# A change to a kernel

A Trainium2 kernel in raw Bass. Each change is traced through the code before it is run; then its result is given, and at the end why.

## The inputs

From the reference program:

~~~python
kernel_name = 'mk_adaln_d1_jaxref_r4_66eb12'
_drawn_inputs = setup_inputs
def setup_inputs(seed: int=0):
    np.random.seed(seed)
    _w = jnp.asarray
    def _L0_attn_setup():
        import jax, jax.numpy as jnp
        import numpy as np
        D_MODEL = 256
        N_HEADS = 16
        TOP_FACTOR = 5
        key = jax.random.key(seed)
        ks = jax.random.split(key, 9)
        B, L, D = (2, 1024, D_MODEL)
        s = 0.02
        return {'x': jax.random.normal(ks[0], (B, L, D), dtype=jnp.float32), 'Wq': jax.random.normal(ks[1], (D, D), dtype=jnp.float32) * s, 'bq': jnp.zeros((D,), dtype=jnp.float32), 'Wk': jax.random.normal(ks[2], (D, D), dtype=jnp.float32) * s, 'bk': jnp.zeros((D,), dtype=jnp.float32), 'Wv': jax.random.normal(ks[3], (D, D), dtype=jnp.float32) * s, 'bv': jnp.zeros((D,), dtype=jnp.float32), 'Wo': jax.random.normal(ks[4], (D, D), dtype=jnp.float32) * s, 'bo': jnp.zeros((D,), dtype=jnp.float32)}
    _L0_attn_in = _L0_attn_setup()
    def _L0_ffn_setup():
        import jax, jax.numpy as jnp
        import numpy as np
        H, F, E, TOPK = (256, 1024, 8, 2)
        B, S = (4, 256)
        key = jax.random.key(seed)
        ks = jax.random.split(key, 7)
        s_h = 1.0 / np.sqrt(H)
        s_f = 1.0 / np.sqrt(F)
        return {'x': jax.random.normal(ks[0], (B, S, H), dtype=jnp.float32), 'router_w': jax.random.uniform(ks[1], (H, E), jnp.float32, -s_h, s_h), 'router_b': jax.random.uniform(ks[2], (E,), jnp.float32, -s_h, s_h), 'w1': jax.random.uniform(ks[3], (E, H, F), jnp.float32, -s_h, s_h), 'b1': jax.random.uniform(ks[4], (E, F), jnp.float32, -s_h, s_h), 'w2': jax.random.uniform(ks[5], (E, F, H), jnp.float32, -s_f, s_f), 'b2': jax.random.uniform(ks[6], (E, H), jnp.float32, -s_f, s_f)}
    _L0_ffn_in = _L0_ffn_setup()
    _L0_c = _w((lambda *s: np.random.randn(*s).astype(np.float32) * 0.05)(2, 256))
    _L0_wmod = _w((lambda *s: np.random.randn(*s).astype(np.float32) * 0.05)(256, 6 * 256) * 256 ** (-0.5))
    _d = {'L0_attn_x': _L0_attn_in['x'], 'L0_attn_Wq': _L0_attn_in['Wq'], 'L0_attn_bq': _L0_attn_in['bq'], 'L0_attn_Wk': _L0_attn_in['Wk'], 'L0_attn_bk': _L0_attn_in['bk'], 'L0_attn_Wv': _L0_attn_in['Wv'], 'L0_attn_bv': _L0_attn_in['bv'], 'L0_attn_Wo': _L0_attn_in['Wo'], 'L0_attn_bo': _L0_attn_in['bo'], 'L0_ffn_router_w': _L0_ffn_in['router_w'], 'L0_ffn_router_b': _L0_ffn_in['router_b'], 'L0_ffn_w1': _L0_ffn_in['w1'], 'L0_ffn_b1': _L0_ffn_in['b1'], 'L0_ffn_w2': _L0_ffn_in['w2'], 'L0_ffn_b2': _L0_ffn_in['b2'], 'L0_c': _L0_c, 'L0_wmod': _L0_wmod}
    _x0 = _d['L0_attn_x']
    _d['L0_attn_x'] = jax.random.normal(jax.random.fold_in(jax.random.key(seed), 1), (2, 2048, 256), dtype=_x0.dtype)
    del _x0
    return _d
def setup_inputs(seed=0):
    import zlib
    import numpy as np
    out = dict(_drawn_inputs(seed))
    spreads = {'L0_attn_bq': (0.0, 0.8),
     'L0_attn_bk': (0.0, 2.0),
     'L0_attn_bv': (0.0, 0.8),
     'L0_attn_bo': (0.0, 0.321)}
    factors = {'L0_attn_Wq': 8.0,
     'L0_attn_Wk': 8.0,
     'L0_attn_Wv': 8.0,
     'L0_attn_Wo': 8.0,
     'L0_ffn_router_b': 6.604,
     'L0_ffn_b1': 26.458,
     'L0_ffn_b2': 8.0}
    for name, (base, spread) in spreads.items():
        noise = np.random.default_rng([zlib.crc32(name.encode()), seed]).standard_normal(out[name].shape)
        drawn = base * np.exp(spread * noise) if base else spread * noise
        out[name] = jnp.asarray(drawn.astype(out[name].dtype))
    for name, factor in factors.items():
        out[name] = (out[name] * factor).astype(out[name].dtype)
    return out
~~~

## The kernel

This version passes the check below. Parts that the changes do not touch are left out, as marked.

~~~python
from contextlib import ExitStack
import concourse.bass as bass
from concourse import mybir
F32 = mybir.dt.float32
BF16 = mybir.dt.bfloat16
F16 = mybir.dt.float16
I32 = mybir.dt.int32
U32 = mybir.dt.uint32
ALU = mybir.AluOpType
ACT = mybir.ActivationFunctionType
AX = mybir.AxisListType.X
P = 128
B, L, D = 2, 2048, 256
# ... lines 14 to 16 left out
TPB = L // P
NT = B * TPB
KD = D // P
TOP = L // 5
TOPE = TOP + TOP % 2
QT = -(-TOP // P)
# ... lines 23 to 28 left out
PARTS = 3
# ... lines 30 to 34 left out
E, F, TOPK = 8, 1024, 2
# ... lines 36 to 43 left out
TILES = WHOLE + UNITS // SUB
COLS = TILES * SUB
SPLIT = UNITS // SUB
ROWS = B * L
HW = D + TOPK
WSCALE = 256.0
def wait(eng, sem, value):
    if isinstance(value, int) and value <= 0:
        return
    eng.wait_ge(sem, value)
# ... lines 54 to 58 left out
    def sem(name):
        sems.append(nc.alloc_semaphore(f"{block}_{name}"))
        return sems[-1]
# ... lines 62 to 65 left out
def pipeline(eng, stages, trips=NT):
    lag = len(stages) - 1
    def step(q, c):
        for s, stage in enumerate(stages):
# ... lines 70 to 73 left out
    head = (lag + 6) // 4
# ... lines 75 to 80 left out
    for c in range(lag):
# ... lines 82 to 86 left out
def raw_of(io, i):
    e, c = divmod(i, PIECES)
# ... lines 89 to 93 left out
def weight_part(cst, i, part):
    e, c = divmod(i, PIECES)
    if c < 2:
        return cst["w1"][:, e, c, part, :]
    return cst["w2"][:, e, (c - 2) * FB // 2:(c - 1) * FB // 2, part, :]
class Chain:
    def __init__(self, eng, sem, base=0):
        self.eng, self.sem, self.base, self.n = eng, sem, base, 0
# ... lines 102 to 105 left out
def setup_block(nc, ctx, io, cst):
    with ExitStack() as own:
        sb, ps, sem = places(nc, own, "setup")
# ... lines 109 to 113 left out
        wt = sb("wt", [P, KD, 3 * D], F32)
        sat = sb("sat", [P, KD, B], F32)
        ca1 = sb("ca1", [P, KD, B], F32)
        satb = sb("satb", [P, KD, B, P], F32)
        bias = sb("bias", [P, 2 * D], F32)
        bkt = sb("bkt", [P, KD], F32)
        p_w = [ps(f"p_w{i}", [P, 512], F32) for i in range(3)]
        p_s = ps("p_s", [P, 2, KD, B], F32)
        p_bias = [ps(f"p_bias{b}", [P, 512], F32) for b in range(B)]
        p_bk = ps("p_bk", [P, KD, B], F32)
        c_here, scale_here, bias_here = sem("c_here"), sem("scale_here"), sem("bias_here")
# ... lines 125 to 130 stand in the diff
        wv = io["wmod"].rearrange("(k p) n -> p k n", p=P)
        with nc.Block() as block:
            @block.sync
            def _(sp):
# ... lines 135 to 143 left out
            def _(act):
                for i, w in enumerate(("Wq", "Wv", "Wk")):
                    act.dma_start(wnat[:, i, :, :], io[w].rearrange("(m p) i -> p m i", p=P)).then_inc(w_here[i], 16)
                for i, b in enumerate(("bq", "bv")):
                    act.dma_start(bias[:, i * D:(i + 1) * D], io[b].rearrange("(a n) -> a n", a=1).broadcast_to([P, D])).then_inc(bias_here, 16)
                with nc.allow_non_contiguous_dma(reason="256 elements of the bias of K"):
                    act.dma_start(bkt[:, :], io["bk"].rearrange("(k p) -> p k", p=P)).then_inc(bias_here, 16)
                act.wait_ge(c_here, 16 * KD)
                act.activation(c_exp[:, :], c_in[:, :], ACT.Exp, scale=-1.0).then_inc(exp_done, 1)
# ... lines 153 to 158 stand in the diff
                step = Chain(pool, g_step)
                pool.memset(cst["eps"][:, :], EPS).then_inc(const_done, 1)
                step(pool.memset(cst["ident"][:, :], 0.0))
                pool.affine_select(out=cst["ident"][:, :], in_=cst["ident"][:, :], compare_op=ALU.not_equal, fill=1.0,
# ... lines 163 to 175 left out
            def _(pe):
                pe.wait_ge(const_done, 3)
                for i in range(3):
# ... lines 179 to 183 left out
                    if i == 0:
                        pe.wait_ge(scale_here, 16)
                        pe.wait_ge(silu_done, 1)
                        for s in range(2):
                            for m in range(KD):
                                for k in range(KD):
                                    last = pe.matmul(p_s[:, s, m, :], wmod[:, k, s * D + m * P:s * D + (m + 1) * P], silu[:, k * B:(k + 1) * B], start=(k == 0), stop=(k == KD - 1))
                        last.then_inc(s_ps, 1)
                pe.wait_ge(satb_done, 1)
                pe.wait_ge(wt_done, 2)
                for b in range(B):
                    for k in range(KD):
                        last = pe.matmul(p_bias[b][:, :], satb[:, k, b, :], wt[:, k, 0:2 * D], start=(k == 0), stop=(k == KD - 1))
                    last.then_inc(bias_ps, 1)
                pe.wait_ge(wt_done, 3)
                for oc in range(KD):
                    for k in range(KD):
                        last = pe.matmul(p_bk[:, oc, :], wt[:, k, 2 * D + oc * P:2 * D + (oc + 1) * P], sat[:, k, :], start=(k == 0), stop=(k == KD - 1))
                last.then_inc(bk_ps, 1)
            @block.vector
            def _(dve):
                step = Chain(dve, v_step)
                dve.wait_ge(exp_done, 1)
                step(dve.tensor_scalar(c_den[:, :], c_exp[:, :], 1.0, None, ALU.add))
                step(dve.reciprocal(c_exp[:, :], c_den[:, :]))
                dve.tensor_tensor(silu[:, :], c_in[:, :], c_exp[:, :], ALU.mult).then_inc(silu_done, 1)
# ... lines 210 to 224 stand in the diff
                    dve.tensor_tensor(cst["biasb"][:, b, :], p_bias[b][:, :], bias[:, :], ALU.add)
                dve.wait_ge(bk_ps, 1)
                dve.tensor_tensor(cst["bkb"][:, :, :], p_bk[:, :, :], bkt[:, :].unsqueeze(2).broadcast_to([P, KD, B]), ALU.add)
def project_block(nc, ctx, io, cst):
    with ExitStack() as own:
        sb, ps, sem = places(nc, own, "project")
        R, BLK = 4, 4
        NB = NT // BLK
        st = sb("st", [P, BLK, 6], F32)
        mv = [sb(f"mv{i}", [P, BLK, 2], F32) for i in range(2)]
# ... lines 235 to 241 stand in the diff
        sq = [sb(f"sq{i}", [P, D], F32) for i in range(2)]
        yk = [sb(f"yk{i}", [P, 512], F32) for i in range(KD)]
        krest = [sb(f"krest{i}", [P, 512], F32) for i in range(KD)]
        k3 = [[sb(f"k3{i}{oc}", [P, PARTS, 512], BF16) for oc in range(KD)] for i in range(2)]
        sgn = sb("sgn", [P, B, D], F32)
        mag = sb("mag", [P, B, D], F32)
        p_h = [ps(f"p_h{i}", [P, 512], F32) for i in range(2)]
        p_qv = [ps(f"p_qv{i}", [P, 2 * D], F32) for i in range(2)]
        p_k = [ps(f"p_k{i}", [P, 512], F32) for i in range(KD)]
# ... lines 251 to 257 stand in the diff
            sem("k_ps"), sem("yk_done"), sem("kpart0_done"), sem("krest_done"), sem("kpart1_done"), sem("kpart2_done"))
        q_saved, k_saved = cst["q_saved"], cst["k_saved"]
        last_y, last_first, last_rest, last_second, last_third = (
            [sem(f"last_y{oc}") for oc in range(KD)], [sem(f"last_first{oc}") for oc in range(KD)], sem("last_rest"), sem("last_second"), sem("last_third"))
        x, mod, wtb, biasb, bkb = cst["x"], cst["mod"], cst["wtb"], cst["biasb"], cst["bkb"]
        q3v = io["q3_d"][0:B * L * H, :].rearrange("(t p h) w -> t p (h w)", p=P, h=H)
        def unrolled(stages):
            for step in range(NT + len(stages) - 1):
                for s, stage in enumerate(stages):
                    if stage is not None and 0 <= step - s < NT:
                        stage(step - s)
        def last_of_block(stage):
            return lambda t: stage(t // BLK) if t % BLK == BLK - 1 else None
        def save_parts(eng, j, oc):
            b, l0 = divmod(j * 512, L)
            n0 = b * H + oc * (P // HD)
            for r in range(PARTS):
                eng.dma_start(io["k3_d"][n0:n0 + P // HD, r, :, l0:l0 + 512], k3[j % 2][oc][:, r, :]).then_inc(k_saved[j % 2], 16)
        with nc.Block() as block:
            @block.sync
            def _(sp):
# ... lines 279 to 281 left out
                def save_k(j):
                    if j == NB - 1:
# ... lines 284 to 286 left out
                    for oc in range(KD):
                        sp.wait_ge(kpart2_done, KD * j + oc + 1)
                        save_parts(sp, j, oc)
                unrolled([None, None, None, None, None, None, None, None, save_q, None, None, last_of_block(save_k)])
            @block.vector
            def _(dve):
                def stats(j):
                    dve.wait_ge(cst["x_here"][j], 16)
                    for i in range(BLK):
                        last = dve.bn_stats(st[:, i, :], x[:, BLK * j + i, :])
                    last.then_inc(st_done, 1)
                    dve.wait_ge(st_done, j + 1)
                    for i in range(BLK):
                        last = dve.bn_aggr(mv[j % 2][:, i, :], st[:, i, :])
# ... lines 301 to 323 stand in the diff
                row = lambda j: mod[:, :, j * D:(j + 1) * D]
                FIX = 5
                def modulation(t):
# ... lines 327 to 329 left out
                    for at, j in ((FIX + 1, 0), (FIX + 5, 3)):
                        if t == at:
                            wait(dve, fixed, 1 if j else 0)
                            dve.tensor_scalar(sgn[:, :, :], row(j), 0.0, 2.0, ALU.is_ge, ALU.mult).then_inc(signs, 1)
                        if t == at + 1:
                            dve.scalar_tensor_tensor(out=mag[:, :, :], in0=row(j), scalar=-1.0, in1=row(j), op0=ALU.mult, op1=ALU.max).then_inc(sizes, 1)
                        if t == at + 2:
                            dve.wait_ge(signs, 1 + (j > 0))
                            dve.tensor_scalar(sgn[:, :, :], sgn[:, :, :], -1.0, None, ALU.add).then_inc(centred, 1)
                        if t == at + 3:
                            dve.wait_ge(sizes, 1 + (j > 0))
                            dve.wait_ge(centred, 1 + (j > 0))
# ... lines 342 to 354 stand in the diff
                        dve.wait_ge(last_first[oc], 1)
                        dve.tensor_tensor(krest[oc][:, :], yk[oc][:, :], k3[(NB - 1) % 2][oc][:, 0, :], ALU.subtract).then_inc(last_rest, 1)
                    for oc in range(KD):
                        dve.wait_ge(last_second, oc + 1)
                        dve.tensor_tensor(k3[(NB - 1) % 2][oc][:, 2, :], krest[oc][:, :], k3[(NB - 1) % 2][oc][:, 1, :], ALU.subtract).then_inc(last_third, 1)
                last_keys()
            @block.gpsimd
            def _(pool):
                def heads(a):
                    return a[:, :].rearrange("p (h d) -> p h d", h=H)
                def second(t):
                    pool.wait_ge(part0_done, t + 1)
                    wait(pool, part2_done, t - R + 1)
                    pool.tensor_tensor(heads(rest[t % R]), heads(y[t % R]), q3[t % 8][:, :, 1, :], ALU.subtract).then_inc(rest_done, 1)
                def third(t):
                    pool.wait_ge(part1_done, t + 1)
                    pool.tensor_tensor(q3[t % 8][:, :, 3, :], heads(rest[t % R]), q3[t % 8][:, :, 2, :], ALU.subtract).then_inc(part2_done, 1)
                def second_k(j):
                    for oc in range(KD if j < NB - 1 else 0):
                        pool.wait_ge(yk_done, KD * j + oc + 1)
                        pool.wait_ge(kpart0_done, KD * j + oc + 1)
                        wait(pool, kpart2_done, KD * (j - 1) + oc + 1)
                        pool.tensor_tensor(krest[oc][:, :], yk[oc][:, :], k3[j % 2][oc][:, 0, :], ALU.subtract).then_inc(krest_done, 1)
                def third_k(j):
                    for oc in range(KD if j < NB - 1 else 0):
                        pool.wait_ge(kpart1_done, KD * j + oc + 1)
                        pool.tensor_tensor(k3[j % 2][oc][:, 2, :], krest[oc][:, :], k3[j % 2][oc][:, 1, :], ALU.subtract).then_inc(kpart2_done, 1)
                unrolled([None, None, None, None, None, second, third, last_of_block(second_k), None, last_of_block(third_k)])
            @block.scalar
            def _(act):
                def deviation(j):
# ... lines 386 to 396 stand in the diff
                    act.wait_ge(y_done, t + 1)
                    wait(act, q_saved[t % 8], 16 * (t // 8))
                    act.activation(q3[t % 8][:, :, 0:2, :], y[t % R][:, :].rearrange("p (h d) -> p h d", h=H).unsqueeze(2).broadcast_to([P, H, 2, HD]), ACT.Copy).then_inc(part0_done, 1)
                    wait(act, norm_done, t - 1)
                    act.activation(sq[t % 2][:, :], y[t % R][:, :], ACT.Square).then_inc(sq_done, 1)
                def second(t):
                    act.wait_ge(rest_done, t + 1)
                    act.activation(q3[t % 8][:, :, 2, :], rest[t % R][:, :].rearrange("p (h d) -> p h d", h=H), ACT.Copy).then_inc(part1_done, 1)
                def first_k(j):
                    b = j * BLK // TPB
# ... lines 407 to 422 stand in the diff
                            act.wait_ge(last_rest, oc + 1)
                            act.activation(k3[j % 2][oc][:, 1, :], krest[oc][:, :], ACT.Copy).then_inc(last_second, 1)
                        act.wait_ge(last_third, KD)
                        save_parts(act, j, 1)
                        return
                    for oc in range(KD):
                        act.wait_ge(krest_done, KD * j + oc + 1)
                        act.activation(k3[j % 2][oc][:, 1, :], krest[oc][:, :], ACT.Copy).then_inc(kpart1_done, 1)
                deviation(0)
# ... lines 432 to 461 stand in the diff
                    b, c = divmod(i, 2)
                    wait(pe, mod_done, i - 1)
                    for k in range(KD):
                        last = pe.matmul(p_mod[i % 2][:, :], cst["silub"][:, k * B + b, :], cst["wmod"][:, k, (c + 1) * 512:(c + 2) * 512], start=(k == 0), stop=(k == KD - 1))
                    last.then_inc(mod_ps, 1)
                unrolled([None, turn_h, None, project, last_of_block(project_k)])
def select_block(nc, ctx, io, cst):
    with ExitStack() as own:
        sb, ps, sem = places(nc, own, "select")
# ... lines 471 to 483 left out
        cnt = sb("cnt", [P, 3], F16)
        tot = sb("tot", [P, 4], F32)
        room = sb("room", [P, 1], F32)
        same, before = cst["same"], cst["before"]
# ... lines 488 to 492 left out
        ramp = sb("ramp", [P, TPB * GH, SLOT_L], F16)
        token = sb("token", [P, TPB], F16)
# ... lines 495 to 513 left out
        WR = 4
        wraw = [half2[:, 2 * (WR + i) * WCH:2 * (WR + i + 1) * WCH].bitcast(F32) for i in range(WR)]
        w_here, whi_done, scaled_done, wlo_done = [sem(f"w_here{i}") for i in range(WR)], sem("whi_done"), sem("scaled_done"), sem("wlo_done")
        WFIRST, WLAST = 0, E * PIECES // 2
        W, CLEARS = D, 8
        attn = io["attn_d"][0:B * L * H, :].rearrange("r d -> (r d)").rearrange("(c p a w) -> c p a w", c=CLEARS, p=P, w=W)
        with nc.Block() as block:
            @block.sync
            def _(sp):
                for c in range(CLEARS):
                    sp.dma_start(attn[c], cst["zero"][:, 0:W].unsqueeze(1).broadcast_to([P, NT // CLEARS, W])).then_inc(cleared, 16)
                for i in range(8):
                    sp.wait_ge(cst["q_saved"][i], 16 * NT // 8)
                for i in range(2):
                    sp.wait_ge(cst["k_saved"][i], 16 * KD * PARTS * (NT // 4) // 2)
# ... lines 529 to 543 left out
            def _(pool):
# ... lines 545 to 563 left out
                for i in range(WFIRST, WLAST):
                    pool.wait_ge(scaled_done, i - WFIRST + 1)
                    pool.tensor_tensor(weight_part(cst, i, 1), raw_tile(wraw[i % WR], i), weight_part(cst, i, 0), ALU.subtract).then_inc(wlo_done, 1)
            @block.scalar
            def _(act):
                for i in range(WFIRST, WLAST):
                    act.wait_ge(w_here[i % WR], 16 * ((i - WFIRST) // WR + 1))
                    act.activation(weight_part(cst, i, 0), raw_tile(wraw[i % WR], i), ACT.Copy, scale=WSCALE).then_inc(whi_done, 1)
                    act.wait_ge(whi_done, i - WFIRST + 1)
                    act.activation(raw_tile(wraw[i % WR], i), raw_tile(wraw[i % WR], i), ACT.Copy, scale=WSCALE).then_inc(scaled_done, 1)
                act.wait_ge(lanes_ready, 1)
                for g in range(GN):
                    act.activation(lane1[:, g, :, :, :], lanef[:, :, g * GH:(g + 1) * GH].unsqueeze(3).broadcast_to([P, TPB, GH, SLOT_L]), ACT.Copy).then_inc(spread_done, 1)
# ... lines 577 to 677 left out
def attend_block(nc, ctx, io, cst):
    with ExitStack() as own:
        sb, ps, sem = places(nc, own, "attend")
# ... lines 681 to 731 left out
        with nc.Block() as block:
            @block.sync
            def _(sp):
                def load_k(n, u):
                    wait(sp, b_ps, TPB * (n - U + 1))
                    rows = io["k3_d"][bass.ds(n, 1)].rearrange("a r d l -> (a r d) l")
                    for at, count in STACK_K:
                        sp.dma_start(kt[u][at * HD:(at + count) * HD, :], rows[0:count * HD, :]).then_inc(k_here[u], 16)
                steps(sp, load_k)
            @block.gpsimd
            def _(pool):
# ... lines 743 to 760 left out
                def turn(n, at):
                    wait(pool, a_done, min(NA * (n + 1) + TURNS[at], NA * N))
# ... lines 763 to 853 left out
            def _(act):
                def queries(n, u):
                    act.wait_ge(q_ps, n + 1)
                    wait(act, b_ps, TPB * (n - U + 1))
                    act.activation(qt[u][0:KR, 0:TOP], q_bank[0:KR, 0:TOP], ACT.Copy).then_inc(q_done, 1)
                def max_rows(n, u):
                    act.wait_ge(mrow_ps, n + 1)
                    act.activation(qt[u][KR:KR + 2, 0:TOP], p_mb[KR:KR + 2, 0:TOP], ACT.Copy).then_inc(mrow_done, 1)
                def probability(n, j):
                    act.wait_ge(b_ps, TPB * n + j + 1)
                    wait(act, pv_ps, GRP * (n - 1) + j // GRP + 1)
                    act.activation(prob[:, j, :], tile_bank(j)[:, 0:TOP], ACT.Exp, scale=SCALE).then_inc(prob_done, 1)
                def products(n):
                    act.wait_ge(pv_ps, GRP * (n + 1))
                    wait(act, out_ps, n)
                    act.activation(pvs[:, :], p_o[:, 0:TOP], ACT.Copy).then_inc(pvs_done, 1)
# ... lines 870 to 998 left out
def route_block(nc, ctx, io, cst):
    with ExitStack() as own:
# ... lines 1001 to 1010 left out
        sb, ps, sem = places(nc, tiles, "route")
# ... lines 1012 to 1017 left out
        at = [sb(f"at{i}", [P, D], F32) for i in range(2)]
# ... lines 1019 to 1022 left out
        mv = [sb(f"mv2{i}", [P, 2], F32) for i in range(4)]
        sd = [sb(f"sd2{i}", [P, 1], F32) for i in range(2)]
        rstd = [sb(f"rstd2{i}", [P, 1], F32) for i in range(2)]
        p_t = [ps(f"p_t{i}", [P, 512], F32) for i in range(2)]
        p_y = [ps(f"p_y{i}", [P, 512], F32) for i in range(2)]
        p_h = [ps(f"p_h{i}", [P, 512], F32) for i in range(2)]
# ... lines 1029 to 1038 left out
        whi_done, wlo_done = [sem(f"whi_done{i}") for i in range(2)], [sem(f"wlo_done{i}") for i in range(2)]
        w_here = [sem(f"w_here{i}") for i in range(2)]
        WFIRST = E * PIECES // 4
# ... lines 1042 to 1047 left out
        def part_of(t, c, part):
            at = bass.ds(WFIRST + t // 4, 1)
# ... lines 1050 to 1053 left out
        wt_ps, wt_done, res_step, norm_step = sem("wt_ps"), sem("wt_done"), sem("res_step"), sem("norm_step")
# ... lines 1055 to 1059 left out
        with nc.Block() as block:
            @block.sync
            def _(sp):
                LATE = 8
                def load(t, c):
# ... lines 1065 to 1070 left out
                    if c % 2:
                        wait(sp, wlo_done[c // 2], t // 4)
                        at = bass.ds(WFIRST + t // 4, 1)
# ... lines 1074 to 1140 left out
            def _(pool):
# ... lines 1142 to 1157 left out
                def scatter_last(c):
                    n, g = N - 1, GN - 1
                    rows, at = (cst["otail"][:, g, :], cst["tidx"][:, g:g + 1]) if c == QT - 1 else (cst["outs"][n % 2][:, c, :], cst["idx"][:, n, c:c + 1])
                    pool.indirect_dma_start(out=io["attn_d"], out_offset=bass.IndirectOffsetOnAxis(ap=at, axis=0), in_=rows, in_offset=None).then_inc(scattered, 16)
                def bias(t, c):
# ... lines 1163 to 1175 left out
            def _(dve):
# ... lines 1177 to 1191 left out
                def low_part(t, c):
                    if c % 2:
                        dve.wait_ge(whi_done[c // 2], t // 4 + 1)
                        dve.scalar_tensor_tensor(out=part_of(t, c, 1), in0=piece(c), scalar=WSCALE, in1=part_of(t, c, 0),
                                                 op0=ALU.mult, op1=ALU.subtract).then_inc(wlo_done[c // 2], 1)
                def normal(t, c):
# ... lines 1198 to 1201 left out
                    dve.tensor_scalar(xn[c % 2][:, :], x2[c][:, :], mv[c][:, 0:1], rstd[c % 2][:, 0:1], ALU.subtract, ALU.mult).then_inc(xn_done, 1)
# ... lines 1203 to 1207 left out
        with ExitStack() as mine:
# ... lines 1209 to 1234 left out
            whole, first, wends, limit = (sb(x_, [P, E], F32) for x_ in ("whole", "first", "wends", "limit"))
# ... lines 1236 to 1250 left out
            with nc.Block() as block:
# ... lines 1252 to 1258 left out
                def _(act):
# ... lines 1260 to 1262 left out
                    for g in range(GROUPS):
                        if g >= SPREAD:
                            act.activation(col1[:, g, :, :], flat(colf)[:, g * GE:(g + 1) * GE].unsqueeze(2).broadcast_to([P, GE, COLS]), ACT.Copy).then_inc(col_spread, 1)
                        act.activation(lane1[:, g, :, :], flat(lanef)[:, g * GE:(g + 1) * GE].unsqueeze(2).broadcast_to([P, GE, P]), ACT.Copy).then_inc(lane_spread, 1)
                @block.tensor
                def _(pe):
# ... lines 1269 to 1271 left out
                    pe.matmul(pm[:, NT * E:2 * NT * E], full[:, :], hot, start=True, stop=True).then_inc(rank_ps, 1)
# ... lines 1273 to 1283 left out
                def _(dve):
# ... lines 1285 to 1297 left out
                    dve.tensor_tensor(dl[:, :], m[1][:, :], m[0][:, :], ALU.subtract).then_inc(dl_done, 1)
# ... lines 1299 to 1389 left out
def expert_block(nc, ctx, io, cst):
    with ExitStack() as own:
        sb, ps, sem = places(nc, own, "expert")
# ... lines 1393 to 1408 left out
        x_ps, xhi_done, xlo_done, h_ps, relu_done, hhi_done, hlo_done, y_ps, y_done = (
            sem("x_ps"), sem("xhi_done"), sem("xlo_done"), sem("h_ps"), sem("relu_done"), sem("hhi_done"), sem("hlo_done"), sem("y_ps"), sem("y_done"))
# ... lines 1411 to 1420 left out
        def steps(eng, body):
            first, last = SPLIT + 1, TILES - 2
# ... lines 1423 to 1437 left out
        with nc.Block() as block:
            @block.sync
            def _(sp):
                def fetch(j):
                    e = [expert_of(sp, j, True, s) for s in range(SUB)]
                    for g in range(G):
                        if not isinstance(j, int) or j > 0:
                            sp.wait_ge(h_ps, G * (j - 1) + g + 1)
# ... lines 1446 to 1454 left out
            def _(pool):
# ... lines 1456 to 1463 left out
                def scatter(j, u, split):
                    wait(pool, y_saved[1 - u], 16 * SUB * ((j + u) // 2))
                    for s in range(SUB):
                        pool.wait_ge(y_done, SUB * j + (s + 1 if split or isinstance(j, int) and j == TILES - 1 else SUB))
# ... lines 1468 to 1482 left out
            def _(pe):
# ... lines 1484 to 1491 left out
                def hidden(j, u, g, e, split):
# ... lines 1493 to 1511 left out
                    last.then_inc(h_ps, 1)
                def output(j, u, g, e, split):
                    s, half = divmod(g, 2)
                    if half == 0:
                        wait(pe, y_done, SUB * j + s - SUB + 1)
# ... lines 1517 to 1549 left out
            def _(act):
                def high(j, u):
                    act.wait_ge(x_ps, j + 1)
                    wait(act, h_ps, G * (j - 1))
                    act.activation(xhi[u][:, :, :], p_x[:, :, :], ACT.Copy).then_inc(xhi_done, 1)
                def body(j, u, split, was_split):
                    e = [expert_of(act, j, split, s) for s in range(SUB if split else 1)]
                    width = P if split else MT
                    for g in range(G):
                        act.wait_ge(h_ps, G * j + g + 1)
# ... lines 1560 to 1569 left out
                def late(j, s):
                    wait(act, gbr_done, SUB * (j - 1) + s + 1)
                    act.activation(gbp[s][:, :], gb(1), ACT.Copy, scale=cst["batch"][:, 1, bass.ds(SUB * j + s, 1)]).then_inc(gbp_done, 1)
# ... lines 1573 to 1577 left out
            def _(dve):
                def finish(j, u, s, split):
# ... lines 1580 to 1585 left out
                    dve.scalar_tensor_tensor(out=ys[u][:, s, :], in0=p_2[s][:, 0:D], scalar=1.0 / WSCALE, in1=b2, op0=ALU.mult, op1=ALU.add).then_inc(low_done if split else sum_done, 1)
                    if split:
                        dve.wait_ge(low_done, SUB * j + s + 1)
                        dve.scalar_tensor_tensor(out=ys[u][:, s, :], in0=p_2[s][:, D:2 * D], scalar=1.0 / WSCALE, in1=ys[u][:, s, :], op0=ALU.mult, op1=ALU.add).then_inc(sum_done, 1)
                    dve.wait_ge(gbp_done, SUB * j + s + 1)
                    wait(dve, y_done, SUB * (j - 1) + s + 1)
# ... lines 1592 to 1594 left out
                    dve.scalar_tensor_tensor(out=ys[u][:, s, :], in0=ys[u][:, s, :], scalar=gate[u][:, s:s + 1], in1=gbr[s][:, :], op0=ALU.mult, op1=ALU.mult).then_inc(y_done, 1)
# ... lines 1596 to 1598 left out
                def low(j, u):
                    dve.wait_ge(xhi_done, j + 1)
                    dve.tensor_tensor(xlo[u][:, :, :], p_x[:, :, :], xhi[u][:, :, :], ALU.subtract).then_inc(xlo_done, 1)
                def gates(j, u):
# ... lines 1603 to 1605 left out
                    wait(dve, y_done, SUB * (j - 1))
                    dve.tensor_reduce(gate[u][:, :], both[u][:, :, :], AX, ALU.add).then_inc(gate_done, 1)
                def body(j, u, split, was_split):
                    if has(j + 2):
                        rows_of(j + 2, u)
                    for g in range(G):
# ... lines 1612 to 1615 left out
                        dve.tensor_tensor(hlo[u][:, 2 * g:2 * g + 2, :], hr[g % 2][:, :, :], hhi[u][:, 2 * g:2 * g + 2, :], ALU.subtract).then_inc(hlo_done, 1)
                        if g == 1 and has(j + 1):
                            low(j + 1, 1 - u)
# ... lines 1619 to 1624 left out
                low(0, 0)
# ... lines 1626 to 1629 left out
def build_program(nc, io):
    with ExitStack() as ctx:
        sb = lambda name, shape, dt: ctx.enter_context(nc.sbuf_tensor(name, shape, dt))[:]
# ... lines 1633 to 1636 left out
        cst = dict(ident=sb("ident", [P, P], F32), identb=sb("identb", [P, P], BF16), eps=sb("eps", [P, 1], F32))
        cst.update(mod=sb("mod", [P, B, 4 * D], F32), idx=sb("idx", [P, N, QT - 1], U32), tidx=sb("tidx", [P, N // 4], U32))
        with ExitStack() as att:
            persist = lambda name, shape: ctx.enter_context(nc.sbuf_tensor(name, shape, F32))
            cst.update(outs=[persist(f"outs{i}", [P, QT - 1, HD]) for i in range(2)], otail=persist("otail", [P, N // 4, HD]))
            with ExitStack() as pre:
                right = lambda name, shape, dt: pre.enter_context(nc.sbuf_tensor(name, shape, dt, side="right"))[:]
                cst.update(v=att.enter_context(nc.sbuf_tensor("v", [P, TPB, B, D], F32, side="right"))[:])
                cst.update(same=right("same", [P, P], F16), before=right("before", [P, P], F16))
                _, _, kept = places(nc, pre, "kept")
                cst.update(q_saved=[kept(f"q_saved{i}") for i in range(8)], k_saved=[kept(f"k_saved{i}") for i in range(2)])
                cst.update(nrm=right("nrm", [P, TPB, B, H], F32), zero=right("zero", [P, B * L * D // (P * NT)], F32))
                with ExitStack() as early:
                    sb = lambda name, shape, dt: early.enter_context(nc.sbuf_tensor(name, shape, dt))[:]
# ... lines 1651 to 1657 stand in the diff
                cst.update(w1=sb("w1", [P, E, KD, 2, F], F16), w2=sb("w2", [P, E, FB, 2, D], F16), wo=sb("wo", [P, KD, D], F32), bo=sb("bo", [P, D], F32),
                           rw=sb("rw", [P, KD, E], F32), rb=sb("rb", [P, E], F32), b1n=sb("b1n", [E * FB, P], F32), b2=sb("b2", [P, E, D], F32))
                select_block(nc, ctx, io, cst)
            attend_block(nc, ctx, io, cst)
        sb = lambda name, shape, dt: ctx.enter_context(nc.sbuf_tensor(name, shape, dt))[:]
        cst.update(b1t=sb("b1t", [P, E * FB], F32),
                   take=sb("take", [P, COLS], U32), drop=sb("drop", [P, COLS], U32), pick=sb("pick", [P, COLS, TOPK], F32), batch=sb("batch", [P, B, COLS], F32), expert=sb("expert", [P, JOBS], I32))
# ... lines 1665 to 1684 left out
~~~

## The check

Each version is built for the chip and then run in the instruction-level simulator with its race detector on. The run must end, and the outputs must be finite and agree with the reference within bounds. A version can fail by a data race, a semaphore race, a deadlock, NaN or inf, wrong values, a read of memory that it has not written, or a refusal by the build. The simulator fills memory that was never written with NaN and refuses most reads of bytes that still belong to an earlier tile.

## Change 1, to the kernel above

~~~diff
--- before.py
+++ after.py
@@ -125,6 +125,7 @@
         w_here = [sem(f"w_here{i}") for i in range(3)]
         exp_done, silu_done, const_done, g_step, v_step = sem("exp_done"), sem("silu_done"), sem("const_done"), sem("g_step"), sem("v_step")
         s_ps, s_done, satb_done, wt_ps, wt_done, wtb_done = sem("s_ps"), sem("s_done"), sem("satb_done"), sem("wt_ps"), sem("wt_done"), sem("wtb_done")
+        whi_done = sem("whi_done")
         bias_ps, bk_ps, bias_done = sem("bias_ps"), sem("bk_ps"), sem("bias_done")
         wmod, x = cst["wmod"], cst["x"]
         xv = io["x"].rearrange("b (t p) d -> p (b t) d", p=P)
@@ -153,6 +154,11 @@
                 for i in range(3):
                     act.wait_ge(wt_ps, i + 1)
                     act.activation(wt[:, :, i * D:(i + 1) * D], p_w[i][:, :].rearrange("p (k n) -> p k n", k=KD), ACT.Copy).then_inc(wt_done, 1)
+                    act.wait_ge(s_done, 2)
+                    act.wait_ge(wt_done, i + 1)
+                    for b in range(B):
+                        for k in range(KD):
+                            act.activation(cst["wtb"][:, b, k, 0, i * D:(i + 1) * D], wt[:, k, i * D:(i + 1) * D], ACT.Copy, scale=ca1[:, k, b:b + 1]).then_inc(whi_done, 1)
             @block.gpsimd
             def _(pool):
                 pool.memset(cst["zero"][:, :], 0.0)
@@ -210,15 +216,16 @@
                 dve.wait_ge(silu_done, 1)
                 dve.tensor_copy(cst["silub"][:, :, :], silu[:, :].unsqueeze(2).broadcast_to([P, KD * B, P]))
                 dve.wait_ge(s_ps, 1)
-                dve.tensor_scalar(ca1[:, :, :], p_s[:, 1, :, :], 1.0, None, ALU.add).then_inc(s_done, 1)
+                dve.tensor_scalar(ca1[:, :, :], p_s[:, 1, :, :], 1.0, WSCALE, ALU.add, ALU.mult).then_inc(s_done, 1)
                 dve.tensor_copy(sat[:, :, :], p_s[:, 0, :, :]).then_inc(s_done, 1)
                 dve.wait_ge(s_done, 2)
                 dve.tensor_copy(satb[:, :, :, :], sat[:, :, :].unsqueeze(3).broadcast_to([P, KD, B, P])).then_inc(satb_done, 1)
                 for i in range(3):
-                    dve.wait_ge(wt_done, i + 1)
                     for b in range(B):
                         for k in range(KD):
-                            dve.tensor_scalar(cst["wtb"][:, b, k, i * D:(i + 1) * D], wt[:, k, i * D:(i + 1) * D], ca1[:, k, b:b + 1], None, ALU.mult)
+                            dve.wait_ge(whi_done, (i * B + b) * KD + k + 1)
+                            dve.scalar_tensor_tensor(out=cst["wtb"][:, b, k, 1, i * D:(i + 1) * D], in0=wt[:, k, i * D:(i + 1) * D], scalar=ca1[:, k, b:b + 1],
+                                                     in1=cst["wtb"][:, b, k, 0, i * D:(i + 1) * D], op0=ALU.mult, op1=ALU.subtract)
                 dve.wait_ge(bias_here, 48)
                 for b in range(B):
                     dve.wait_ge(bias_ps, b + 1)
@@ -235,7 +242,9 @@
         sd = [sb(f"sd{i}", [P, BLK], F32) for i in range(2)]
         rstd = [sb(f"rstd{i}", [P, BLK], F32) for i in range(2)]
         h = [sb(f"h{i}", [P, D], F32) for i in range(R)]
-        ht = [sb(f"ht{i}", [P, KD, BLK, P], F32) for i in range(2)]
+        hthi = [sb(f"hthi{i}", [P, KD, BLK, P], F16) for i in range(2)]
+        htlo = [sb(f"htlo{i}", [P, KD, BLK, P], F16) for i in range(2)]
+        shift = [sb(f"shift{i}", [P, BLK], F32) for i in range(2)]
         y = [sb(f"y{i}", [P, D], F32) for i in range(R)]
         rest = [sb(f"rest{i}", [P, D], F32) for i in range(R)]
         q3 = [sb(f"q3{i}", [P, H, HELD, HD], BF16) for i in range(8)]
@@ -251,7 +260,8 @@
         p_mod = [ps(f"p_mod{i}", [P, 512], F32) for i in range(2)]
         st_done, mv_done, sd_done, rstd_done = sem("st_done"), sem("mv_done"), sem("sd_done"), sem("rstd_done")
         mod_ps, mod_done, signs, sizes, centred, fixed = sem("mod_ps"), sem("mod_done"), sem("signs"), sem("sizes"), sem("centred"), sem("fixed")
-        h_done, h_ps, ht_done = sem("h_done"), sem("h_ps"), sem("ht_done")
+        h_done, h_ps, hthi_done, htlo_done = [sem(f"h_done{i}") for i in range(2)], sem("h_ps"), sem("hthi_done"), sem("htlo_done")
+        shift_done = sem("shift_done")
         qv_ps, y_done, v_done, part0_done, sq_done = sem("qv_ps"), sem("y_done"), sem("v_done"), sem("part0_done"), sem("sq_done")
         rest_done, part1_done, part2_done, norm_done = sem("rest_done"), sem("part1_done"), sem("part2_done"), sem("norm_done")
         k_ps, yk_done, kpart0_done, krest_done, kpart1_done, kpart2_done = (
@@ -301,23 +311,32 @@
                     last.then_inc(mv_done, 1)
                 def invert(j):
                     dve.wait_ge(sd_done, j + 1)
+                    for i in (1, 3):
+                        wait(dve, h_done[1], BLK // 2 * (j - 2) + (i + 1) // 2)
                     dve.reciprocal(rstd[j % 2][:, :], sd[j % 2][:, :]).then_inc(rstd_done, 1)
+                    dve.wait_ge(rstd_done, j + 1)
+                    dve.scalar_tensor_tensor(out=shift[j % 2][:, :], in0=mv[j % 2][:, :, 0], scalar=-1.0, in1=rstd[j % 2][:, :], op0=ALU.mult, op1=ALU.mult).then_inc(shift_done, 1)
                 def norm(t):
                     j, i = divmod(t, BLK)
-                    wait(dve, h_ps, t - R + 1)
-                    dve.wait_ge(rstd_done, j + 1)
-                    dve.tensor_scalar(h[t % R][:, :], x[:, t, :], mv[j % 2][:, i, 0:1], rstd[j % 2][:, i:i + 1], ALU.subtract, ALU.mult).then_inc(h_done, 1)
+                    if t % 2 == 0:
+                        wait(dve, h_ps, t - R + 1)
+                        dve.wait_ge(shift_done, j + 1)
+                        dve.tensor_scalar(h[t % R][:, :], x[:, t, :], rstd[j % 2][:, i:i + 1], shift[j % 2][:, i:i + 1], ALU.mult, ALU.add).then_inc(h_done[0], 1)
                     if i == 1 and j + 1 < NB:
                         stats(j + 1)
                     if i == 3 and j + 1 < NB:
                         invert(j + 1)
+                def low(t):
+                    dve.wait_ge(hthi_done, t + 1)
+                    at = lambda a: a[t // BLK % 2][:, :, t % BLK, :]
+                    dve.tensor_tensor(at(htlo), p_h[t % 2][:, 0:D].rearrange("p (k n) -> p k n", k=KD), at(hthi), ALU.subtract).then_inc(htlo_done, 1)
                 def evacuate(t):
                     dve.wait_ge(qv_ps, t + 1)
                     wait(dve, sq_done, t - R + 1)
                     wait(dve, rest_done, t - R + 1)
                     b = t // TPB
-                    dve.tensor_tensor(y[t % R][:, :], p_qv[t % 2][:, 0:D], biasb[:, b, 0:D], ALU.add).then_inc(y_done, 1)
-                    dve.tensor_tensor(cst["v"][:, t % TPB, b, :], p_qv[t % 2][:, D:2 * D], biasb[:, b, D:2 * D], ALU.add).then_inc(v_done, 1)
+                    dve.scalar_tensor_tensor(out=y[t % R][:, :], in0=p_qv[t % 2][:, 0:D], scalar=1.0 / WSCALE, in1=biasb[:, b, 0:D], op0=ALU.mult, op1=ALU.add).then_inc(y_done, 1)
+                    dve.scalar_tensor_tensor(out=cst["v"][:, t % TPB, b, :], in0=p_qv[t % 2][:, D:2 * D], scalar=1.0 / WSCALE, in1=biasb[:, b, D:2 * D], op0=ALU.mult, op1=ALU.add).then_inc(v_done, 1)
                 def squares(t):
                     dve.wait_ge(sq_done, t + 1)
                     dve.tensor_reduce(cst["nrm"][:, t % TPB, t // TPB, :], sq[t % 2][:, :].rearrange("p (h d) -> p h d", h=H), AX, ALU.add).then_inc(norm_done, 1)
@@ -342,13 +361,16 @@
                             dve.scalar_tensor_tensor(out=row(j), in0=mag[:, :, :], scalar=0.25, in1=sgn[:, :, :], op0=ALU.max, op1=ALU.mult).then_inc(fixed, 1)
                 stats(0)
                 invert(0)
-                unrolled([norm, None, None, None, evacuate, squares, modulation])
+                for step in range(NT + 6):
+                    for lag, stage in ((0, norm), (4, evacuate), (2, low), (5, squares), (6, modulation)):
+                        if 0 <= step - lag < NT:
+                            stage(step - lag)
                 def last_keys():
                     dve.wait_ge(k_ps, KD * NB)
                     dve.wait_ge(krest_done, KD * (NB - 1))
-                    dve.tensor_scalar(yk[1][:, :], p_k[1][:, :], bkb[:, 1, B - 1:B], None, ALU.add).then_inc(last_y[1], 1)
+                    dve.tensor_scalar(yk[1][:, :], p_k[1][:, :], 1.0 / WSCALE, bkb[:, 1, B - 1:B], ALU.mult, ALU.add).then_inc(last_y[1], 1)
                     dve.wait_ge(k_saved[(NB - 1) % 2], 16 * KD * PARTS * ((NB - 1) // 2))
-                    dve.tensor_scalar(k3[(NB - 1) % 2][1][:, 0, :], p_k[1][:, :], bkb[:, 1, B - 1:B], None, ALU.add).then_inc(last_first[1], 1)
+                    dve.tensor_scalar(k3[(NB - 1) % 2][1][:, 0, :], p_k[1][:, :], 1.0 / WSCALE, bkb[:, 1, B - 1:B], ALU.mult, ALU.add).then_inc(last_first[1], 1)
                     dve.wait_ge(kpart2_done, KD * (NB - 1))
                     for oc in range(KD):
                         dve.wait_ge(last_y[oc], 1)
@@ -386,11 +408,17 @@
                     act.wait_ge(mv_done, j + 1)
                     wait(act, rstd_done, j - 1)
                     act.activation(sd[j % 2][:, :], mv[j % 2][:, :, 1], ACT.Sqrt, bias=cst["eps"][:, 0:1]).then_inc(sd_done, 1)
+                def norm(t):
+                    j, i = divmod(t, BLK)
+                    if t % 2:
+                        wait(act, h_ps, t - R + 1)
+                        act.wait_ge(shift_done, j + 1)
+                        act.activation(h[t % R][:, :], x[:, t, :], ACT.Identity, scale=rstd[j % 2][:, i:i + 1], bias=shift[j % 2][:, i:i + 1]).then_inc(h_done[1], 1)
                 def copy_ht(t):
                     act.wait_ge(h_ps, t + 1)
                     wait(act, qv_ps, t - 2 * BLK + 1)
                     wait(act, k_ps, KD * (t // BLK - 1))
-                    act.activation(ht[t // BLK % 2][:, :, t % BLK, :], p_h[t % 2][:, 0:D].rearrange("p (k n) -> p k n", k=KD), ACT.Copy).then_inc(ht_done, 1)
+                    act.activation(hthi[t // BLK % 2][:, :, t % BLK, :], p_h[t % 2][:, 0:D].rearrange("p (k n) -> p k n", k=KD), ACT.Copy).then_inc(hthi_done, 1)
                     if t % BLK == 0 and t // BLK + 1 < NB:
                         deviation(t // BLK + 1)
                 def first(t):
@@ -407,16 +435,16 @@
                     if j == NB - 1:
                         act.wait_ge(k_ps, KD * j + 1)
                         act.wait_ge(krest_done, KD * (j - 1) + 1)
-                        act.activation(yk[0][:, :], p_k[0][:, :], ACT.Identity, bias=bkb[:, 0, b:b + 1]).then_inc(last_y[0], 1)
+                        act.activation(yk[0][:, :], p_k[0][:, :], ACT.Identity, bias=bkb[:, 0, b:b + 1], scale=1.0 / WSCALE).then_inc(last_y[0], 1)
                         act.wait_ge(k_saved[j % 2], 16 * KD * PARTS * (j // 2))
-                        act.activation(k3[j % 2][0][:, 0, :], p_k[0][:, :], ACT.Identity, bias=bkb[:, 0, b:b + 1]).then_inc(last_first[0], 1)
+                        act.activation(k3[j % 2][0][:, 0, :], p_k[0][:, :], ACT.Identity, bias=bkb[:, 0, b:b + 1], scale=1.0 / WSCALE).then_inc(last_first[0], 1)
                         return
                     for oc in range(KD):
                         act.wait_ge(k_ps, KD * j + oc + 1)
                         wait(act, krest_done, KD * (j - 1) + oc + 1)
-                        act.activation(yk[oc][:, :], p_k[oc][:, :], ACT.Identity, bias=bkb[:, oc, b:b + 1]).then_inc(yk_done, 1)
+                        act.activation(yk[oc][:, :], p_k[oc][:, :], ACT.Identity, bias=bkb[:, oc, b:b + 1], scale=1.0 / WSCALE).then_inc(yk_done, 1)
                         wait(act, k_saved[j % 2], 16 * KD * PARTS * (j // 2))
-                        act.activation(k3[j % 2][oc][:, 0, :], p_k[oc][:, :], ACT.Identity, bias=bkb[:, oc, b:b + 1]).then_inc(kpart0_done, 1)
+                        act.activation(k3[j % 2][oc][:, 0, :], p_k[oc][:, :], ACT.Identity, bias=bkb[:, oc, b:b + 1], scale=1.0 / WSCALE).then_inc(kpart0_done, 1)
                 def second_k(j):
                     if j == NB - 1:
                         for oc in range(KD):
@@ -432,30 +460,33 @@
                 for i in range(4):
                     act.wait_ge(mod_ps, i + 1)
                     act.activation(mod[:, i // 2, (i % 2) * 512:(i % 2 + 1) * 512], p_mod[i % 2][:, :], ACT.Copy).then_inc(mod_done, 1)
-                unrolled([None, None, copy_ht, None, first, second, last_of_block(first_k), None, last_of_block(second_k)])
+                unrolled([norm, None, copy_ht, None, first, second, last_of_block(first_k), None, last_of_block(second_k)])
             @block.tensor
             def _(pe):
                 def turn_h(t):
-                    pe.wait_ge(h_done, t + 1)
-                    wait(pe, ht_done, t - 1)
+                    pe.wait_ge(h_done[t % 2], t // 2 + 1)
+                    wait(pe, htlo_done, t - 1)
                     for k in range(KD):
                         last = pe.transpose(p_h[t % 2][:, k * P:(k + 1) * P], h[t % R][:, k * P:(k + 1) * P], cst["ident"][:, :])
                     last.then_inc(h_ps, 1)
                 def project(t):
-                    pe.wait_ge(ht_done, t + 1)
+                    pe.wait_ge(htlo_done, t + 1)
                     wait(pe, y_done, t - 1)
                     wait(pe, v_done, t - 1)
-                    for k in range(KD):
-                        last = pe.matmul(p_qv[t % 2][:, :], ht[t // BLK % 2][:, k, t % BLK, :], wtb[:, t // TPB, k, 0:2 * D], start=(k == 0), stop=(k == KD - 1))
+                    for n, (hp, part) in enumerate(((hthi, 0), (hthi, 1), (htlo, 0))):
+                        for k in range(KD):
+                            last = pe.matmul(p_qv[t % 2][:, :], hp[t // BLK % 2][:, k, t % BLK, :], wtb[:, t // TPB, k, part, 0:2 * D],
+                                             start=(n == 0 and k == 0), stop=(n == 2 and k == KD - 1))
                     last.then_inc(qv_ps, 1)
                 def project_k(j):
                     b = j * BLK // TPB
                     for oc in range(KD):
                         wait(pe, kpart0_done, KD * (j - 1) + oc + 1)
                         wait(pe, yk_done, KD * (j - 1) + oc + 1)
-                        for k in range(KD):
-                            last = pe.matmul(p_k[oc][:, :], wtb[:, b, k, 2 * D + oc * P:2 * D + (oc + 1) * P], ht[j % 2][:, k, :, :].rearrange("p t n -> p (t n)"),
-                                             start=(k == 0), stop=(k == KD - 1))
+                        for n, (hp, part) in enumerate(((hthi, 0), (hthi, 1), (htlo, 0))):
+                            for k in range(KD):
+                                last = pe.matmul(p_k[oc][:, :], wtb[:, b, k, part, 2 * D + oc * P:2 * D + (oc + 1) * P], hp[j % 2][:, k, :, :].rearrange("p t n -> p (t n)"),
+                                                 start=(n == 0 and k == 0), stop=(n == 2 and k == KD - 1))
                         last.then_inc(k_ps, 1)
                 pe.wait_ge(cst["rows_here"], 16)
                 for i in range(4):
@@ -1651,7 +1682,7 @@
                     _, _, sem = places(nc, early, "load")
                     cst.update(x_here=[sem(f"x_here{i}") for i in range(NT // 4)], rows_here=sem("rows_here"))
                     cst.update(wmod=sb("wmod", [P, KD, 6 * D], F32), silub=sb("silub", [P, KD * B, P], F32), x=sb("x", [P, NT, D], F32),
-                               wtb=sb("wtb", [P, B, KD, 3 * D], F32), biasb=sb("biasb", [P, B, 2 * D], F32), bkb=sb("bkb", [P, KD, B], F32))
+                               wtb=sb("wtb", [P, B, KD, 2, 3 * D], F16), biasb=sb("biasb", [P, B, 2 * D], F32), bkb=sb("bkb", [P, KD, B], F32))
                     setup_block(nc, ctx, io, cst)
                     project_block(nc, ctx, io, cst)
                 sb = lambda name, shape, dt: ctx.enter_context(nc.sbuf_tensor(name, shape, dt))[:]
~~~

### Trace

1. The diff, hunk by hunk.
 - Setup names: new semaphore `whi_done`.
 - Setup scalar: after each `wt` copy, four ACT Copies write `wtb[:, b, k, 0, ...]` with scale `ca1`.
 - Setup vector: `ca1` gains a factor `WSCALE`; the vector loop writes part 1 of `wtb`.
 - Project tiles: `ht` becomes F16 `hthi` and `htlo`; `shift` is new.
 - Project semaphores: `h_done` becomes a pair; `ht_done` becomes `hthi_done` and `htlo_done`; `shift_done` is new.
 - Vector: `invert` also makes `shift`; `norm` keeps even tiles; `low` is new; `evacuate` rescales; the step loop is written out; `last_keys` rescales.
 - Scalar: `norm` takes odd tiles; `copy_ht` writes `hthi`; the key copies gain `scale=1.0 / WSCALE`; the stage list starts with `norm`.
 - Tensor: `turn_h`, `project` and `project_k` use the new waits and three products.
 - Build: `wtb` is `[P, B, KD, 2, 3 * D]` F16.

2. Setup counts. ACT increments `whi_done` in the order i, b, k. DVE waits `(i * B + b) * KD + k + 1`: first 1, for (1,0,1) it is (2+0)*2+1+1 = 6, last (4+1)*2+1+1 = 12. ACT has made 4*3 = 12 by then, and its sixth is (1,0,1). Each wait matches the part 0 read as `in1`. `wt` is covered too, since ACT waited `wt_done` i+1 before that Copy. `ca1` is written by DVE under `s_done`, and both engines wait for 2, the sum of the two increments. The match is exact.

3. Can ACT's new `act.wait_ge(s_done, 2)` close a cycle? It stands after the first `wt` copy. `s_done` needs `s_ps`, which PE makes in its i == 0 turn from `silu_done` and `scale_here`. `silu_done` needs `exp_done`, issued by ACT before the loop. Nothing in that chain needs the second `wt` copy. PE's later waits for `wt_done` 2 and 3 only come later; `p_w` has three separate banks. In PE's turn the part at lines 179 to 183 is left out, but `wt_ps` has three distinct targets. No cycle follows from the printed lines.

4. Setup values. `ca1` = (scale + 1) * 256. Part 0 is wt * ca1 rounded to F16, part 1 the remainder. Wq is about 0.02 * 8 = 0.16, so the scaled weight is about 41 and even a six-sigma one near 250, far below the F16 limit; its remainder is about 0.01, a normal F16 number. `p_bias` and `p_bk` use `satb`, `sat` and unscaled `wt`, so the biases stay unscaled. That agrees with consumers that multiply only the PSUM value by 1/256.

5. Space and legality. `wtb` was 2*2*768*4 = 12288 bytes, now 2*2*2*768*2 = 12288. `ht` was 2*4096 = 8192; the two new pairs are 4*2048 = 8192. `shift` adds 32 bytes. The total cannot be formed and growth is tiny. Four more semaphore names in two blocks are few against the 256 on the core, of which some are reserved. A Copy with a `[P, 1]` scale is a form `late` already uses. `low` and `evacuate` each have one PSUM input, which meets the Trainium skill's PSUM rule that a VectorE instruction may take at most one. All SBUF inputs start at partition 0. Matmuls have F16 on both sides, 512 output columns and F32 in one bank.

6. Statistics. `shift` is -mean*rstd, read after `dve.wait_ge(rstd_done, j + 1)`; `mv` is finished because `sd_done` j+1 follows ACT's `mv_done` wait. Is rstd/shift slot j%2 overwritten while ACT still reads it for block j-2? The waits on `h_done[1]` are 2*(j-2)+1 and 2*(j-2)+2. For j = 2 they are 1 and 2: tiles 1 and 3, block 0's odd tiles. For j = 7 they are 11 and 12, tiles 21 and 23, block 5. For j = 0 and 1 they are not positive and are skipped. DVE's own even-tile reads of block j-2 are covered too: `norm(4j-2)`, ahead of `invert(j)`, waited `h_ps` 4j-5, and PE's transpose of tile 4j-6 had waited `h_done[0]`. ACT reads `mv` only in `deviation`, and `stats(j)` follows `invert(j-2)`, which waited for that `sd`. The slot is safe.

7. `h` tiles. Odd t goes to slots 1 and 3 from ACT, even t to 0 and 2 from DVE; R = 4 keeps writers apart. Both wait `h_ps` t-3, the transpose of tile t-4. PE waits `h_done[t % 2]` at t // 2 + 1: t = 0 gives 1, t = 1 gives 1, t = 31 gives 16, the total of each. One engine increments each semaphore. ACT's read of `x` follows `shift_done`, hence DVE's `x_here` wait.

8. `p_h` and the halves. ACT reads `p_h[t % 2]` after `h_ps`; DVE `low` reads the same bank only after `hthi_done` t+1, so the Trainium skill's bank collision between two readers cannot occur. PE rewrites the bank at t after `htlo_done` t-1, meaning `low(t-2)` and through it ACT's copy. `hthi` slot reuse at t = 8: ACT waits `qv_ps` 1 and `k_ps` 2, tile 0 and block 0; at t = 31, `qv_ps` 24 and `k_ps` 12, tile 23 and block 5. `htlo` inherits this through `hthi_done`. DVE's old read of `hthi` for t-8 is ordered before ACT's new write through `turn_h`'s `htlo_done` wait and `h_ps`. `project_k(j)` runs after `project(4j+3)`, which waited `htlo_done` 4j+4.

9. Deadlock among the shifted stages. Take tile t.
 - h at step t; `turn_h` at PE step t+1; `copy_ht` at ACT step t+2; `low` at DVE step t+2; `project` at PE step t+3; `evacuate` at DVE step t+4.
 - `turn_h(t+2)` precedes `project(t)` in PE step t+3 and needs `low(t)`, DVE step t+2.
 - DVE step t+2 runs `evacuate(t-2)` before `low(t)`; it needs `project(t-2)`, PE step t+1, which needs `low(t-2)` at DVE step t.
 - ACT step t+2 begins with `norm(t+2)`, needing `turn_h(t-2)` from PE step t-1.
 - `stats(j+1)` is DVE step 4j+1, `deviation(j+1)` ACT step 4j+2, `invert(j+1)` DVE step 4j+3, first use at step 4j+4.
 - `invert(j+1)` needs ACT tile 4j-1, step 4j-1. `first(t)` needs `norm_done` t-1, `squares(t-2)` at DVE step t+3.
 Every need points to an earlier step or an earlier stage of the same step on another queue. The startup mod copies depend on PE and its mod matmuls, not on `norm`. The last trips use `range(NT + 6)`, so `modulation(31)` runs at step 37, as in the old seven-stage list. No cycle.

10. Values out. The product sum is hi*hi + hi*lo + lo*hi. `start` is set on n == 0, k == 0 only and `stop` on the last, so one group per bank holds all six matmuls. The dropped lo*lo is near 2^-24 of the product. y, v, yk, `k3` and both `last_keys` copies all apply 1/256 before the bias. `sq` and `nrm` come from y, already rescaled. The top-query choice could flip only on a near tie, at roughly F32 error.

11. Weighing. No fault was met. The riskiest new access is the overwrite of `rstd` and `shift` while ACT normalises odd tiles, closed by `wait(dve, h_done[1], BLK // 2 * (j - 2) + (i + 1) // 2)`. Next is `low`'s read of `p_h`, closed by `wait(pe, htlo_done, t - 1)`. Residual risk is numeric sensitivity in the selection and left-out lines. The forecast is a pass.

Verdict before the run: it passes the check (chance of passing: 89 in 100).

### Result

The version passed the check.

## Why change 1 passed

A near version failed with a data race:

~~~text
RaceCondition: Single-core race (core 0)
READ(setup_wt) without proper synchronization with prior op WRITE(setup_wt) which is Activation instruction #8, but this READ is only synchronized with Activation instructions through #7.
Prior Instruction I-75 : ACT Activation wait:S[setup_wt_ps]>=1 out=[dt.float32@setup_wt_set:[[1536, 128], [768, 2], [1, 256]]] in=[dt.float32@setup_p_w0_set:[[512, 128], [1, 512]], 0, 1, 0] func=ActivationFunctionType.Copy  update:S[setup_wt_done]++1
[cut]
~~~

From that version to this one:

~~~diff
--- before.py
+++ after.py
@@ -156,4 +156,5 @@
                     act.activation(wt[:, :, i * D:(i + 1) * D], p_w[i][:, :].rearrange("p (k n) -> p k n", k=KD), ACT.Copy).then_inc(wt_done, 1)
                     act.wait_ge(s_done, 2)
+                    act.wait_ge(wt_done, i + 1)
                     for b in range(B):
                         for k in range(KD):
~~~

The added ACT loop reads `wt` right after the same engine wrote it. `act.activation(wt[:, :, i * D:(i + 1) * D], ...)` increments `wt_done`, and the four Copies into part 0 of `wtb` start only after `act.wait_ge(wt_done, i + 1)`.

The near version lacks exactly that line. Its message names the write of `setup_wt` from `setup_p_w0_set`, so i = 0, as Activation instruction #8, and a READ synchronized only through #7. The reader's engine is cut, but the printed waits leave the first new ACT Copy: DVE reads `wt` only after a `whi_done` increment from a later ACT Copy, and PE only after `wt_done` 2. `act.wait_ge(s_done, 2)` does not help, because DVE's `s_done` increments do not follow ACT's `wt` write.

The deciding rule follows from the message and the one-line repair: off TensorE, program order on one engine does not order a read after a write. The Trainium skill's VectorE page agrees that a same-engine read-after-write needs a semaphore. Its ScalarE measurement covers only an accumulator output used as the next `scale`; a stale `wt` on a chip is not run.

The removed `dve.wait_ge(wt_done, i + 1)` is replaced soundly. DVE waits `whi_done` at `(i * B + b) * KD + k + 1`, 1 to 12, and each increment comes from an ACT Copy behind the `wt_done` wait. Before the change ACT never read `wt`; the removed DVE wait protected DVE's read, and PE had its own `wt_done` waits.

The trace in hindsight. The forecast was right. Step 2 holds the deciding fact, "ACT waited `wt_done` i+1 before that Copy", but uses it for DVE's read and never says that ACT's own read depends on it. Step 11 ranks the `rstd` and `shift` overwrite and the `p_h` read as riskiest, and leaves out the line the near version lost. Recounted and correct: 6 and 12 for `whi_done`, 11 and 12 for `h_done[1]`, 24 and 12 for the `hthi` slot, 8192 and 32 bytes. Step 3 rested partly on left-out PE lines. The pass settles in the simulator its cycle doubt and the selection sensitivity of step 10; it settles nothing about the chip.

To carry over. When a change makes an engine read a tile it has just written itself, look between the two for a wait on that write's own semaphore, or for another wait or an explicit drain that covers the write. When another engine's wait on that semaphore is removed, check that its new wait follows from it.
